# A change to a kernel

A Trainium2 kernel in raw Bass for eight cores. Each change is traced through the code before it is run; then its result is given, and at the end why.

## The inputs

From the reference program:

~~~python
kernel_name = 'mk_recurrent_d1_jaxref_4096_84cf19'
def setup_inputs(seed: int = 0):
    np.random.seed(seed)
    _w = jnp.asarray
    def _L0_attn_setup():
        import math
        import jax, jax.numpy as jnp
        import numpy as np
        NUM_HEADS = 32
        HIDDEN = 4096
        HEAD_DIM = HIDDEN // NUM_HEADS
        NEG_INF = -1e+30
        def _alibi_slopes(n: int) -> jnp.ndarray:
            cp2 = 2 ** math.floor(math.log2(n))
            base = 2.0 ** (-2.0 ** (-(math.log2(cp2) - 3)))
            slopes = base ** np.arange(1, cp2 + 1, dtype=np.float64)
            if cp2 != n:
                extra_base = 2.0 ** (-2.0 ** (-(math.log2(2 * cp2) - 3)))
                rem = min(cp2, n - cp2)
                extra = extra_base ** np.arange(1, 1 + 2 * rem, 2, dtype=np.float64)
                slopes = np.concatenate([slopes, extra])
            return jnp.asarray(slopes, dtype=jnp.float32)
        key = jax.random.key(seed)
        k1, k2, k3 = jax.random.split(key, 3)
        B, S = (2, 2048)
        hidden_states = jax.random.normal(k1, (B, S, HIDDEN), dtype=jnp.float32)
        Wqkv = jax.random.normal(k2, (HIDDEN, NUM_HEADS * HEAD_DIM + 2 * HEAD_DIM), dtype=jnp.float32) * 0.02
        Wo = jax.random.normal(k3, (HIDDEN, HIDDEN), dtype=jnp.float32) * 0.02
        return {'hidden_states': hidden_states, 'Wqkv': Wqkv, 'Wo': Wo}
    _L0_attn_in = _L0_attn_setup()
    def _L0_ffn_setup():
        import jax, jax.numpy as jnp
        import numpy as np
        HIDDEN = 4096
        INTER = 11008
        SPARSITY = 0.5
        def _ternary_weight(key, out_dim, in_dim, sparsity):
            k_mask, k_sign = jax.random.split(key)
            nonzero = jax.random.bernoulli(k_mask, 1.0 - sparsity, (out_dim, in_dim))
            sign = jnp.where(jax.random.bernoulli(k_sign, 0.5, (out_dim, in_dim)), 1.0, -1.0)
            return (nonzero * sign).astype(jnp.float32)
        key = jax.random.key(seed)
        kx, kg, ku, kd, ksg, ksu, ksd = jax.random.split(key, 7)
        x = jax.random.normal(kx, (4, 2048, HIDDEN), dtype=jnp.float32)
        Wg = _ternary_weight(kg, INTER, HIDDEN, SPARSITY)
        Wu = _ternary_weight(ku, INTER, HIDDEN, SPARSITY)
        Wd = _ternary_weight(kd, HIDDEN, INTER, SPARSITY)
        ag = jax.random.uniform(ksg, (INTER,), dtype=jnp.float32, minval=0.5, maxval=1.5) / np.sqrt(HIDDEN)
        au = jax.random.uniform(ksu, (INTER,), dtype=jnp.float32, minval=0.5, maxval=1.5) / np.sqrt(HIDDEN)
        ad = jax.random.uniform(ksd, (HIDDEN,), dtype=jnp.float32, minval=0.5, maxval=1.5) / np.sqrt(INTER)
        return {'x': x, 'Wg': Wg, 'Wu': Wu, 'Wd': Wd, 'ag': ag, 'au': au, 'ad': ad}
    _L0_ffn_in = _L0_ffn_setup()
    _d = {
        "L0_attn_hidden_states": _L0_attn_in["hidden_states"],
        "L0_attn_Wqkv": _L0_attn_in["Wqkv"],
        "L0_attn_Wo": _L0_attn_in["Wo"],
        "L0_ffn_Wg": _L0_ffn_in["Wg"],
        "L0_ffn_Wu": _L0_ffn_in["Wu"],
        "L0_ffn_Wd": _L0_ffn_in["Wd"],
        "L0_ffn_ag": _L0_ffn_in["ag"],
        "L0_ffn_au": _L0_ffn_in["au"],
        "L0_ffn_ad": _L0_ffn_in["ad"],
    }
    _x0 = _d["L0_attn_hidden_states"]
    _d["L0_attn_hidden_states"] = jax.random.normal(jax.random.fold_in(jax.random.key(seed), 1), (2, 4096, 4096), dtype=_x0.dtype)
    del _x0
    return _d
~~~

## The kernel

This version passes the check below. Parts that the changes do not touch are left out, as marked.

~~~python
import math
from contextlib import ExitStack
import numpy as np
import concourse.bass as bass
import concourse.mybir as mybir
from concourse.bass_utils import run_bass_kernel_spmd
F32 = mybir.dt.float32
BF16 = mybir.dt.bfloat16
AF = mybir.ActivationFunctionType
ALU = mybir.AluOpType
AX = mybir.AxisListType
B, S, HID, NH, DH, INTER = 2, 4096, 4096, 32, 128, 11008
HC = HID // 128
IC = INTER // 128
NBLK = S // 128
OWN = 32
TQ = NBLK * OWN
OTH = 128 - OWN
SCALE = 1.0 / math.sqrt(DH)
EPS = 1e-5
NEG = -1e30
NU = 2 * NH
SLOTS = 32
BOFF = 6
WOFF = BOFF + 4
RING = 4
TAIL = 5
FIRST = 12
LNM = 14
def _alibi_slopes(n=NH):
    cp2 = 2 ** math.floor(math.log2(n))
    base = 2.0 ** (-(2.0 ** (-(math.log2(cp2) - 3))))
    slopes = base ** np.arange(1, cp2 + 1, dtype=np.float64)
    if cp2 != n:
        extra_base = 2.0 ** (-(2.0 ** (-(math.log2(2 * cp2) - 3))))
        rem = min(cp2, n - cp2)
        extra = extra_base ** np.arange(1, 1 + 2 * rem, 2, dtype=np.float64)
        slopes = np.concatenate([slopes, extra])
    return slopes.astype(np.float64)
SLOPES = _alibi_slopes()
NCH = (16, 32)
def width(half, c):
    return 512 - 32 * (c - 16 * half) if c >= 16 * half else 512
UOFF = ([], [])
UTOT = []
# ... lines 46 to 51 left out
def cum(n):
    return 48 * (n // 2) + 16 * (n % 2)
def rcum(n):
    return 12 * (n // 2) + 4 * (n % 2)
def slot_chunk(n, t):
    if n < 0 or n >= NU:
        return None
    if n % 2 == 1:
        return t
    return t // 2 if t % 2 == 0 else None
M = {}
_c = 16512
def _put(name, nbytes):
    global _c
    M[name] = _c
    _c = (_c + nbytes + 31) // 32 * 32
# ... lines 68 to 89 left out
M["xtile"] = 101760
# ... lines 91 to 106 left out
WDP = ((0, 22), (22, 44), (44, 65), (65, 86))
HLOADS = [("hA", 0, 10), ("hA", 10, 20), ("hA", 20, 30), ("hA", 30, 40),
          ("hB", 40, 49), ("hB", 49, 58),
          ("hC", 58, 67), ("hC", 67, 76), ("hC", 76, 86)]
S_BK = (4, 5)
PV_BK, RS_BK = 6, 7
def main_items():
    ffn = [(kind, ic) for ic in range(IC) for kind in ("g", "u")]
    items, done = ffn[:FIRST] + [("q", 0)], FIRST
    start = 32 * (FIRST + 1)
    total = 32 * (len(ffn) + NH - TAIL) - start
    for h in range(1, NH):
        at = start + int(total * (2 * h - 0.7) / (NU + 1.3))
        upto = (at // 32 - 1 - h) // 2 * 2
        items += ffn[done:upto] + [("q", h)]
        done = upto
    return items + ffn[done:]
ITEMS = main_items()
NPAIR = 32 * len(ITEMS)
def other_runs(x):
    runs, o = [], 256 * x
    while o < 256 * (x + 1):
        blk, r = o // OTH, o % OTH
        n = min(OTH - r, 256 * (x + 1) - o)
        whole = (256 * (x + 1) - o) // OTH
        if r == 0 and whole > 1:
            runs.append((o - 256 * x, whole * OTH, blk, 0, whole))
            o += whole * OTH
        else:
            runs.append((o - 256 * x, n, blk, r, 1))
            o += n
    return runs
def x_buf(i):
    return i % 3 if i < 8 else i % 2
def x_turn(i):
    return sum(x_buf(j) == x_buf(i) for j in range(i + 1))
def x_after(i):
    return next((j for j in range(i + 1, 32) if x_buf(j) == x_buf(i)), None)
def s_banks(sched):
    uses = [ev for ev in sched if ev[0] in ("a", "top", "spr", "cmb")]
    return uses, {use: k for k, use in enumerate(uses)}
def schedule():
    ev = []
    pos, released, pending = 0, 0, []
    def main(upto):
        nonlocal pos
        if upto > pos:
            ev.append(("m", pos, upto))
            pos = upto
    def release():
        nonlocal released
        if pending:
            ev.append(("gate", pending.pop()))
        while released < pos // 32:
            if ITEMS[released][0] == "u" and pending:
                ev.append(("gate", pending.pop()))
            ev.append(("rel", released))
            if ITEMS[released][0] == "g":
                pending.append(released)
            released += 1
    def turn(i, pairs, last):
        for g in range(8):
            if g == 7 and i + 1 < 32:
                ev.append(("ln", i + 1))
            ev.append(("tr", i, g))
            release()
            main(pos + (pairs if g < 7 else last))
    ev.append(("ln", 0))
    for i in range(8):
        ev.append(("nm", i))
        if i >= 4:
            ev.append(("mh", (i - 4) // 2, 0, 16 * (i % 2), 16 * (i % 2) + 16))
        turn(i, 0, 0)
        if i in (3, 7):
            ev.append(("kv", i // 4))
    ev.append(("mh", 0, 1, 0, 32))
    ev.append(("mh", 1, 1, 0, 32))
    pos = 64
    for i in range(8, 32):
        ev.append(("nm", i))
        turn(i, 1, LNM - 7)
        if i % 2 == 1:
            ev.append(("kv", 2 + (i - 8) // 2))
    for q in range(8):
        ev.append(("vt", q))
        main(pos + 1)
    main(32 * (FIRST + 1))
    release()
    last = 32 * (NU + 1) + WOFF + 5
    plan, cost, cols = [], [], []
    for g in range(last):
        p, t = g // 32, g % 32
        head, mid, tail, w, pe = [], [], [], 350, 0
        wn, wc = (g - WOFF) // 32 - 1, slot_chunk((g - WOFF) // 32 - 1, (g - WOFF) % 32)
        if t == WOFF % 32 and 1 <= p - 1 <= NU:
            head += [("pvc", p - 2), ("rh", p - 2)]
        c = slot_chunk(p, t)
        if c is not None:
            head.append(("a", p, c))
            w += 350 + int(1.04 * width(p % 2, c))
            pe += width(p % 2, c)
        if g >= 1:
            c0 = slot_chunk((g - 1) // 32, (g - 1) % 32)
            if c0 is not None:
                mid.append(("g", (g - 1) // 32, c0))
        if t == 0 and p % 2 == 0 and p // 2 + 1 < NH and p < NU:
            mid.append(("hb", p // 2 + 1))
        if t == 3 and 1 <= p <= NU:
            mid.append(("mx", p - 1))
            w += 1300
        if t == WOFF + 1 and 1 <= p - 1 <= NU:
            mid.append(("rl", p - 2))
            w += 700
        if t == WOFF + 4 and 1 <= p - 1 <= NU:
            mid.append(("nrm", p - 2))
            w += 4200
        bn, bc = (g - BOFF) // 32 - 1, slot_chunk((g - BOFF) // 32 - 1, (g - BOFF) % 32)
        if bc is not None:
            mid.append(("b", bn, bc))
            w += 160 + int(1.04 * width(bn % 2, bc))
# ... lines 227 to 250 left out
    for (before, behind), w, pe in zip(plan, cost, cols):
# ... lines 252 to 264 left out
def build_nc():
    nc = bass.Bass("TRN2", target_bir_lowering=False)
    def din(name, shape):
        return nc.dram_tensor(name, shape, F32, kind="ExternalInput").ap()
# ... lines 269 to 272 left out
    wkv4 = din("wkv4", [2, 128, HC, 128])
# ... lines 274 to 283 left out
    outT = nc.dram_tensor("outT", [HC, 128, TQ], F32, kind="ExternalOutput").ap()
    h_d = nc.dram_tensor("h_d", [IC, 128, TQ], BF16, kind="Internal").ap()
    at_d = nc.dram_tensor("at_d", [NH, 128, TQ], BF16, kind="Internal").ap()
    s_d = nc.dram_tensor("s_d", [HC, 128, TQ], F32, kind="Internal").ap()
    def sb(name, shape, dt, at=None, off=0):
        return nc.alloc_sbuf_tensor_at(name, shape, dt, offset=M[at or name] + off).ap()
    ones_bf = sb("ones_bf", [128, 128], BF16)
# ... lines 291 to 299 left out
    mv = sb("mv", [128, 2, 2], F32)
    varp = sb("varp", [128, 2, 1], F32)
    lcol = sb("lcol", [128, 2, 1], F32)
    rstd = sb("rstd", [128, 2, 1], F32)
# ... lines 304 to 306 left out
    xn = sb("xn", [128, HC, TQ], BF16)
# ... lines 308 to 320 left out
    i32 = sb("i32", [128, 128], BF16)
    wring = sb("wring", [128, RING, HC, 128], BF16)
    sgs = sb("sgs", [128, 2, 512], F32)
    hst = sb("hst", [128, 2, TQ], BF16)
    xtile = [sb(f"xtile{i}", [128, HID], F32, at="xtile", off=i * 16384) for i in (0, 1)]
    xtile.append(sb("xtile2", [128, HID], F32, at="xcv"))
    xntok = sb("xntok", [128, HID], BF16)
    vT = sb("vT", [128, S], BF16)
    wkv = sb("wkv", [128, 2, HC, 128], BF16)
    xcv = sb("xcv", [128, HC, 256], BF16)
    atT = sb("atT", [128, NH, TQ], BF16)
    wo = sb("wo", [128, 2, HC, 128], BF16)
# ... lines 333 to 338 left out
    sE = sb("sE", [128, 2, 512], F32)
    xE = sb("xE", [128, 2, 512], F32)
    def hview(ic, half):
        reg = "hA" if ic < 40 else "hB" if ic < 58 else "hC"
        t, o = hreg[reg]
        return t[:, ic - o, 512 * half:512 * half + 512]
    ktv = ktsb.rearrange("d (j r) -> d j r", r=128)
    vTv = vT.rearrange("d (j r) -> d j r", r=128)
    P = nc.alloc_psum_tensor("P", [128, 8, 512], F32).ap()
    est = ExitStack()
    SM = {}
    names = ["c0", "c1", "c2", "c3", "c4", "c5", "c6", "c7", "ones",
             "x0", "x1", "x2", "bs", "mvs", "stat", "ln", "rstd", "xn", "trp", "trev", "wkv", "kv",
             "kve", "vtp", "vte",
             "qt", "skp", "s", "u", "mk", "ac", "acc", "tm", "mxr", "mh", "mx",
             "mbp", "mbe", "w", "p", "pv", "rs", "pvc", "rh", "rl", "rt", "cbe", "rz", "at", "atd",
             "w0", "w1", "w2", "w3", "fm", "sil", "gg", "cs", "h", "hd0", "hd1",
             "atl", "wo0", "wo1", "om", "oa", "ob", "sd0", "sd1",
             "wd0", "wd1", "wd2", "wd3", "ea", "dm", "gE", "gs", "o", "sl0", "sl1",
             "xl0", "xl1", "out0", "out1"]
    names += [f"hl{j}" for j in range(len(HLOADS))]
    for s_ in names:
        SM[s_] = est.enter_context(nc.semaphore("s_" + s_))
    sched = schedule()
    s_uses, s_turn = s_banks(sched)
    def s_bank(*use):
        return P[:, S_BK[s_turn[use] % 2], :]
    with nc.Block() as block:
        @block.sync
        def _(q):
# ... lines 369 to 372 left out
            def x_load(i):
                src = (x_own[i * 128:(i + 1) * 128, :] if i < 8
                       else x_oth[(i - 8) * 128:(i - 7) * 128, :])
                q.dma_start(xtile[x_buf(i)][:], src).then_inc(SM[f"x{x_buf(i)}"], 16)
            def at_store(m):
                q.wait_ge(SM["at"], m + 1)
                q.dma_start(at_d[m // 2, :, 512 * (m % 2):512 * (m % 2) + 512], at[:]
                            ).then_inc(SM["atd"], 16)
                if m == NU - 1:
                    q.wait_ge(SM["atd"], 16 * NU)
                    q.wait_ge(SM["pv"], cum(NU))
                    q.wait_ge(SM["rs"], rcum(NU))
                    for j in range(8):
                        q.dma_start(atT[:, 4 * j:4 * j + 4, :],
                                    at_d[4 * j:4 * j + 4, :, :].rearrange("h d t -> d h t")
                                    ).then_inc(SM["atl"], 16)
            def h_store(ic):
                q.wait_ge(SM["h"], ic + 1)
                q.dma_start(h_d[ic, :, :], hst[:, ic % 2, :]).then_inc(SM[f"hd{ic % 2}"], 16)
            x_load(0)
            x_load(1)
            x_load(2)
            for ev in sched:
                if ev[0] == "nm" and x_after(ev[1]) is not None:
                    q.wait_ge(SM["xn"], ev[1] + 1)
                    x_load(x_after(ev[1]))
                elif ev[0] == "nrm":
                    at_store(ev[1])
                elif ev[0] == "rel" and ITEMS[ev[1]][0] == "u":
                    h_store(ITEMS[ev[1]][1])
            q.wait_ge(SM["hd0"], 16 * 43)
            q.wait_ge(SM["hd1"], 16 * 43)
            q.wait_ge(SM["fm"], len(ITEMS))
            for j, (reg, lo, hi) in enumerate(HLOADS[:6]):
                t, o = hreg[reg]
                q.dma_start(t[:, lo - o:hi - o, :],
                            h_d[lo:hi, :, :].rearrange("c p t -> p c t")
                            ).then_inc(SM[f"hl{j}"], 16)
            for oc in range(HC):
                q.wait_ge(SM["oa"], oc + 1)
                q.wait_ge(SM["ob"], oc + 1)
                q.dma_start(s_d[oc, :, :], sst[:, oc % 2, :]).then_inc(SM[f"sd{oc % 2}"], 16)
            for j, (reg, lo, hi) in enumerate(HLOADS):
                if j >= 6:
                    t, o = hreg[reg]
                    q.dma_start(t[:, lo - o:hi - o, :],
                                h_d[lo:hi, :, :].rearrange("c p t -> p c t")
                                ).then_inc(SM[f"hl{j}"], 16)
            q.wait_ge(SM["sd0"], 16 * 16)
# ... lines 422 to 431 left out
                                ).then_inc(SM[f"sl{half}"], 16)
                    if e >= 2:
                        q.wait_ge(SM[f"out{half}"], 16 * oc)
                    q.dma_start(xE[:, half, :], x_ownT[oc, :, 512 * half:512 * half + 512]
                                ).then_inc(SM[f"xl{half}"], 16)
            q.wait_ge(SM["out0"], 16 * HC)
            q.wait_ge(SM["out1"], 16 * HC)
        @block.gpsimd
        def _(g):
            g.dma_start(I_bf[:], ident[:, :]).then_inc(SM["c6"], 16)
            g.wait_ge(SM["x1"], 16)
            for f in range(2):
                g.dma_start(wkv[:, f, :, :], wkv4[f, :, :, :]).then_inc(SM["wkv"], 16)
            for k, (kind, idx) in enumerate(ITEMS):
                if k == 0:
                    g.wait_ge(SM["x0"], 32)
                elif k == 2:
                    g.wait_ge(SM["x0"], 48)
                elif k >= RING:
                    g.wait_ge(SM["fm"], k - RING + 1)
                src = {"q": wq4, "g": wg4, "u": wu4}[kind][idx, :, :, :]
                g.dma_start(wring[:, k % RING, :, :], src).then_inc(SM[f"w{k % RING}"], 16)
            g.wait_ge(SM["at"], NU)
            for oc in range(HC):
                if oc >= 2:
                    g.wait_ge(SM["om"], oc - 1)
                g.dma_start(wo[:, oc % 2, :, :], wo4[oc, :, :, :]
                            ).then_inc(SM[f"wo{oc % 2}"], 16)
            g.wait_ge(SM["om"], HC)
            for oc in range(HC):
                for pc, (lo, hi) in enumerate(WDP):
                    if oc >= 1:
                        g.wait_ge(SM["dm"], 4 * (oc - 1) + pc + 1)
                    g.dma_start(wd[:, pc, 0:hi - lo, :], wd4[oc, :, lo:hi, :]
                                ).then_inc(SM[f"wd{pc}"], 16)
        @block.tensor
        def _(t):
            t.wait_ge(SM["c6"], 16)
            t.wait_ge(SM["c0"], 16)
            t.wait_ge(SM["ones"], 3)
            def tr(i, g):
                k = 8 * i + g
                t.wait_ge(SM["xn"], i + 1)
                if k >= 2:
                    t.wait_ge(SM["trev"], k - 1)
                for c in range(4):
                    cc = 4 * g + c
                    ins = t.matmul(P[:, S_BK[k % 2], c * 128:(c + 1) * 128],
                                   xntok[:, cc * 128:(cc + 1) * 128], I_bf[:],
                                   start=True, stop=True)
                ins.then_inc(SM["trp"], 1)
            def kv(x):
                t.wait_ge(SM["wkv"], 32)
                t.wait_ge(SM["trev"], 32 * (x + 1) if x < 2 else 64 + 16 * (x - 1))
                if x >= 1:
                    t.wait_ge(SM["kve"], 2 * x)
                for f in range(2):
                    for cc in range(HC):
                        if x < 2:
                            out = P[:, (PV_BK, RS_BK)[f], :]
                            rhs = xn[:, cc, 512 * x:512 * x + 512]
                        else:
                            out = P[:, (PV_BK, RS_BK)[f], 0:256]
                            rhs = xcv[:, cc, :]
                        ins = t.matmul(out, wkv[:, f, cc, :], rhs,
                                       start=(cc == 0), stop=(cc == HC - 1))
                    ins.then_inc(SM["kv"], 1)
            def vt(q):
                t.wait_ge(SM["kve"], 28)
                if q >= 2:
                    t.wait_ge(SM["vte"], q - 1)
                else:
                    t.wait_ge(SM["trev"], 256)
                for c in range(4):
                    j = 4 * q + c
                    ins = t.matmul(P[:, S_BK[q % 2], c * 128:(c + 1) * 128],
                                   vT[:, j * 128:(j + 1) * 128], I_bf[:], start=True, stop=True)
                ins.then_inc(SM["vtp"], 1)
            def main_half(k, half, lo, hi):
                if lo == 0:
                    t.wait_ge(SM[f"w{k % RING}"], 16)
                    t.wait_ge(SM["trev"], 32 * (half + 1))
                for cc in range(lo, hi):
                    ins = t.matmul(P[:, 2 * k + half, :], wring[:, k, cc, :],
                                   xn[:, cc, 512 * half:512 * half + 512],
                                   start=(cc == 0), stop=(cc == HC - 1))
                if half == 1 and hi == HC:
                    ins.then_inc(SM["fm"], 1)
            def main(lo, hi):
                for p in range(lo, hi):
                    k, cc = p // 32, p % 32
                    st = 2 * (k % 2)
                    if cc == 0:
                        t.wait_ge(SM[f"w{k % RING}"], 16 * (k // RING + 1))
                        if k >= 2:
                            kind, idx = ITEMS[k - 2]
                            t.wait_ge(SM[{"q": "qt", "g": "gg", "u": "h"}[kind]], idx + 1)
                    for half in range(2):
                        ins = t.matmul(P[:, st + half, :], wring[:, k % RING, cc, :],
                                       xn[:, cc, 512 * half:512 * half + 512],
                                       start=(cc == 0), stop=(cc == HC - 1))
                    if cc == HC - 1:
                        ins.then_inc(SM["fm"], 1)
            def take_bank(*use):
                k = s_turn[use]
                if k >= 2:
# ... lines 538 to 542 left out
                    elif prev[0] == "spr":
                        t.wait_ge(SM["mbe"], prev[1] + 1)
                    else:
                        t.wait_ge(SM["cbe"], prev[1] + 1)
                return s_bank(*use)
            def score(n, c):
                h, half = n // 2, n % 2
                N = width(half, c)
                if c == 0:
                    t.wait_ge(SM["qt"], h + 1)
                    if n == 0:
                        t.wait_ge(SM["vte"], 8)
                bank = take_bank("a", n, c)
                t.matmul(bank[:, 0:N], ktsb[:, c * 128:(c + 1) * 128],
                         qt[:, h % 2, 512 * half + 512 - N:512 * half + 512],
                         start=True, stop=True).then_inc(SM["s"], 1)
            def weigh(n, c):
                half = n % 2
                N = width(half, c)
                first, last_c = c == 0, c == NCH[half] - 1
                t.wait_ge(SM["p"], cum(n) + c + 1)
                if first and n >= 1:
                    t.wait_ge(SM["pvc"], n)
                pr = pb[half][:, 2 * UOFF[half][c]:2 * UOFF[half][c] + N]
                t.matmul(P[:, PV_BK, 512 - N:512], vk[:, c, :], pr, start=first, stop=last_c
                         ).then_inc(SM["pv"], 1)
            def row_sums(n, r):
# ... lines 570 to 572 left out
                work = [(c, c % 4, r == 0 and (half == 1 or c == 0), ones_bf[:, 0:32])
                        for c in range(4 * r, 4 * r + 4)]
                if half == 0 and r == 0:
                    work[1:1] = [(0, g, True, zz[:]) for g in (1, 2, 3)]
                for c, g, first, wts in work:
                    N = width(half, c)
                    o = 2 * UOFF[half][c]
                    ins = t.matmul(P[32 * g:32 * g + 32, RS_BK, 512 - N:512], wts,
                                   pb[half][:, o:o + N], start=first, stop=(c >= NCH[half] - 4))
                ins.then_inc(SM["rs"], 1)
            def combine(n):
                t.wait_ge(SM["rl"], n + 1)
                bank = take_bank("cmb", n)
                t.matmul(bank, i32[:], at[:], start=True, stop=False)
                t.matmul(bank, i32[:], rlo[:], start=False, stop=True).then_inc(SM["rt"], 1)
            def top(n):
                t.wait_ge(SM["acc"], n + 1)
                bank = take_bank("top", n)
                for b in range(4):
                    ins = t.transpose(bank[:, b * 128:(b + 1) * 128],
                                      acc[:, n % 2, b * 128:(b + 1) * 128], idf[:])
                ins.then_inc(SM["tm"], 1)
            def spread(n):
                t.wait_ge(SM["mx"], n + 1)
                bank = take_bank("spr", n)
                for b in range(4):
                    o = bank[:, b * 128:(b + 1) * 128]
                    t.matmul(o, mhi[:, b:b + 1].to_broadcast([128, 128]), I_bf[:],
                             start=True, stop=False)
                    ins = t.matmul(o, mlo[:, b:b + 1].to_broadcast([128, 128]), I_bf[:],
                                   start=False, stop=True)
                ins.then_inc(SM["mbp"], 1)
            for ev in sched:
                if ev[0] == "tr":
                    tr(ev[1], ev[2])
                elif ev[0] == "kv":
                    kv(ev[1])
                elif ev[0] == "vt":
                    vt(ev[1])
                elif ev[0] == "mh":
                    main_half(*ev[1:])
                elif ev[0] == "m":
                    main(ev[1], ev[2])
                elif ev[0] == "a":
                    score(ev[1], ev[2])
                elif ev[0] == "top":
                    top(ev[1])
                elif ev[0] == "spr":
                    spread(ev[1])
                elif ev[0] == "cmb":
                    combine(ev[1])
                elif ev[0] == "w":
                    weigh(ev[1], ev[2])
# ... lines 626 to 630 left out
            for oc in range(HC):
                t.wait_ge(SM[f"wo{oc % 2}"], 16 * (oc // 2 + 1))
                if oc >= 4:
                    t.wait_ge(SM["oa"], oc - 3)
                    t.wait_ge(SM["ob"], oc - 3)
                for cc in range(NH):
                    for half in range(2):
                        ins = t.matmul(P[:, (2 * oc + half) % 8, :], wo[:, oc % 2, cc, :],
                                       atT[:, cc, 512 * half:512 * half + 512],
                                       start=(cc == 0), stop=(cc == NH - 1))
                ins.then_inc(SM["om"], 1)
            t.wait_ge(SM["oa"], HC)
            t.wait_ge(SM["ob"], HC)
            first_ic = {lo: j for j, (_, lo, _) in enumerate(HLOADS)}
            for oc in range(HC):
                if oc >= 4:
                    t.wait_ge(SM["gE"], 2 * oc - 6)
                for pc, (lo, hi) in enumerate(WDP):
                    t.wait_ge(SM[f"wd{pc}"], 16 * (oc + 1))
                    for ic in range(lo, hi):
                        if oc == 0 and ic in first_ic:
                            t.wait_ge(SM[f"hl{first_ic[ic]}"], 16)
                        for half in range(2):
                            ins = t.matmul(P[:, 2 * (oc % 4) + half, :], wd[:, pc, ic - lo, :],
                                           hview(ic, half), start=(ic == 0), stop=(ic == IC - 1))
                            if ic == IC - 1 and half == 0:
                                ins.then_inc(SM["ea"], 1)
                    ins.then_inc(SM["dm"], 1)
        @block.vector
        def _(v):
# ... lines 661 to 666 left out
            nac = [0]
            def ln(i):
                v.wait_ge(SM[f"x{x_buf(i)}"], 16 * x_turn(i))
                for j in range(8):
                    ins = v.bn_stats(bst[:, i % 2, j * 6:(j + 1) * 6],
                                     xtile[x_buf(i)][:, j * 512:(j + 1) * 512])
                ins.then_inc(SM["bs"], 1)
                v.wait_ge(SM["bs"], i + 1)
                v.bn_aggr(mv[:, i % 2, :], bst[:, i % 2, :]).then_inc(SM["mvs"], 1)
                v.wait_ge(SM["mvs"], i + 1)
                v.tensor_scalar_add(varp[:, i % 2, :], mv[:, i % 2, 1:2], EPS
                                    ).then_inc(SM["stat"], 1)
            def nm(i):
                v.wait_ge(SM["rstd"], i + 1)
                if i >= 1:
                    v.wait_ge(SM["trp"], 8 * i)
                v.tensor_scalar(xntok[:], xtile[x_buf(i)][:], mv[:, i % 2, 0:1],
                                rstd[:, i % 2, 0:1], ALU.subtract, ALU.mult
                                ).then_inc(SM["xn"], 1)
            def head_bias(h):
                v.tensor_scalar(skp[:, h % 2, :], kpos[:], float(SLOPES[h]), None, ALU.mult
                                ).then_inc(SM["skp"], 1)
            def shift(n, c):
                half = n % 2
                N = width(half, c)
                o = UOFF[half][c]
                if c == 0:
                    v.wait_ge(SM["mbe"], n + 1)
                    v.wait_ge(SM["ac"], cum(n + 1))
                v.tensor_tensor(ub[half][:, o:o + N], ub[half][:, o:o + N],
                                mb[:, n % 2, 512 - N:512], ALU.subtract).then_inc(SM["w"], 1)
            def masked(n, c):
                o = UOFF[n % 2][c]
                v.wait_ge(SM["u"], cum(n) + c + 1)
                v.tensor_tensor(ub[n % 2][:, o:o + OWN], ub[n % 2][:, o:o + OWN], mask[:],
                                ALU.add).then_inc(SM["mk"], 1)
            def greatest(n, c):
                half = n % 2
                N = width(half, c)
# ... lines 706 to 710 left out
                if c == 0:
                    if n >= 2:
                        v.wait_ge(SM["tm"], n - 1)
                    ins = v.tensor_copy(acc[:, n % 2, :], ub[half][:, o:o + N])
                else:
                    v.wait_ge(SM["ac"], nac[0])
                    ins = v.tensor_tensor(acc[:, n % 2, 512 - N:512],
                                          acc[:, n % 2, 512 - N:512], ub[half][:, o:o + N],
                                          ALU.max)
                ins.then_inc(SM["ac"], 1)
                nac[0] += 1
                if c == NCH[half] - 1:
                    v.wait_ge(SM["ac"], nac[0])
                    v.nop().then_inc(SM["acc"], 1)
            def top(n):
                v.wait_ge(SM["tm"], n + 1)
                if n >= 1:
                    v.wait_ge(SM["mbp"], n)
                v.tensor_reduce(mx[:], s_bank("top", n).rearrange("p (b k) -> p b k", k=128),
                                AX.X, ALU.max).then_inc(SM["mxr"], 1)
                v.wait_ge(SM["mxr"], n + 1)
                v.tensor_copy(mhi[:], mx[:]).then_inc(SM["mh"], 1)
                v.wait_ge(SM["mh"], n + 1)
                v.tensor_tensor(mlo[:], mx[:], mhi[:], ALU.subtract).then_inc(SM["mx"], 1)
            def sums_low(m):
                v.wait_ge(SM["rh"], m + 1)
                v.tensor_tensor(rlo[:], P[:, RS_BK, :], at[:], ALU.subtract
                                ).then_inc(SM["rl"], 1)
            def norm(m):
                v.wait_ge(SM["cbe"], m + 1)
                v.reciprocal(rz[:], rz[:]).then_inc(SM["rz"], 1)
                v.wait_ge(SM["rz"], m + 1)
                v.wait_ge(SM["pvc"], m + 1)
                v.tensor_tensor(at[:], pvs[:], rz[:], ALU.mult).then_inc(SM["at"], 1)
            def gate(k, ic):
                st = 2 * (k % 2)
                v.wait_ge(SM["sil"], ic + 1)
                v.scalar_tensor_tensor(sgs[:, :, :], sgs[:, :, :], 1.0, P[:, st:st + 2, :],
                                       ALU.add, ALU.mult).then_inc(SM["gg"], 1)
            def ffn(k, ic):
                st = 2 * (k % 2)
                v.wait_ge(SM["fm"], k + 1)
                v.wait_ge(SM["gg"], ic + 1)
                if ic >= 2:
                    v.wait_ge(SM[f"hd{ic % 2}"], 16 * (ic // 2))
                v.scalar_tensor_tensor(hst[:, ic % 2, :].rearrange("p (b k) -> p b k", k=512),
                                       P[:, st:st + 2, :], au_t[:, ic:ic + 1],
                                       sgs[:, :, :], ALU.mult, ALU.mult
                                       ).then_inc(SM["h"], 1)
            v.wait_ge(SM["c1"], 16)
            v.wait_ge(SM["c2"], 16)
            v.tensor_scalar(ag_t[:], ag_t[:], 0.5, None, ALU.mult).then_inc(SM["cs"], 1)
            v.wait_ge(SM["cs"], 1)
            v.tensor_tensor(au_t[:], au_t[:], ag_t[:], ALU.mult).then_inc(SM["cs"], 1)
            v.wait_ge(SM["cs"], 2)
            head_bias(0)
            for ev in sched:
                if ev[0] == "ln":
                    ln(ev[1])
                elif ev[0] == "nm":
                    nm(ev[1])
                elif ev[0] == "k":
                    masked(ev[1], ev[2])
                elif ev[0] == "g":
                    greatest(ev[1], ev[2])
                elif ev[0] == "hb":
                    head_bias(ev[1])
                elif ev[0] == "b":
                    shift(ev[1], ev[2])
                elif ev[0] == "mx":
                    top(ev[1])
                elif ev[0] == "rl":
                    sums_low(ev[1])
                elif ev[0] == "nrm":
                    norm(ev[1])
                elif ev[0] == "gate":
                    gate(ev[1], ITEMS[ev[1]][1])
                elif ev[0] == "rel" and ITEMS[ev[1]][0] == "u":
                    ffn(ev[1], ITEMS[ev[1]][1])
            for oc in range(HC):
# ... lines 791 to 802 left out
                v.wait_ge(SM[f"xl{half}"], 16 * (oc + 1))
                v.tensor_tensor(xE[:, half, :], xE[:, half, :], sE[:, half, :], ALU.add
                                ).then_inc(SM["o"], 1)
        @block.scalar
        def _(s):
            s.wait_ge(SM["cs"], 2)
            s.wait_ge(SM["c3"], 16)
            def ln(i):
                s.wait_ge(SM["stat"], i + 1)
                s.activation(lcol[:, i % 2, :], varp[:, i % 2, :], AF.Ln).then_inc(SM["ln"], 1)
                s.wait_ge(SM["ln"], i + 1)
                if i >= 2:
                    s.wait_ge(SM["xn"], i - 1)
                s.activation(rstd[:, i % 2, :], lcol[:, i % 2, :], AF.Exp, scale=-0.5
                             ).then_inc(SM["rstd"], 1)
            def tr(i, g):
                k = 8 * i + g
                s.wait_ge(SM["trp"], k + 1)
                if i < 8:
                    dst = xn[:, 4 * g:4 * g + 4, i * 128:(i + 1) * 128]
                else:
                    x = (i - 8) // 2
                    if x >= 1 and i % 2 == 0 and g == 0:
                        s.wait_ge(SM["kv"], 2 * (x + 2))
                    dst = xcv[:, 4 * g:4 * g + 4, 128 * (i % 2):128 * (i % 2) + 128]
                s.activation(dst, P[:, S_BK[k % 2], :].rearrange("p (c t) -> p c t", t=128),
                             AF.Copy).then_inc(SM["trev"], 1)
            def kv(x):
                for f, dst in ((0, ktv), (1, vTv)):
                    s.wait_ge(SM["kv"], 2 * x + f + 1)
                    bk = (PV_BK, RS_BK)[f]
                    if x < 2:
                        d = dst[:, 16 * x:16 * x + 16, 0:OWN]
                        src = P[:, bk, :].rearrange("d (j r) -> d j r", r=OWN)
                        ins = s.activation(d, src, AF.Copy)
                    else:
                        for first, n, blk, r, nb in other_runs(x - 2):
                            d = dst[:, blk:blk + nb, OWN + r:OWN + r + n // nb]
                            src = P[:, bk, first:first + n].rearrange("d (j r) -> d j r", j=nb)
                            ins = s.activation(d, src, AF.Copy)
                    ins.then_inc(SM["kve"], 1)
            def vt(q):
                s.wait_ge(SM["vtp"], q + 1)
                s.activation(vk[:, 4 * q:4 * q + 4, :],
                             P[:, S_BK[q % 2], :].rearrange("p (c d) -> p c d", d=128),
                             AF.Copy).then_inc(SM["vte"], 1)
            def qt_out(k, h):
                s.wait_ge(SM["fm"], k + 1)
                if h >= 2:
                    s.wait_ge(SM["s"], 48 * (h - 1))
                s.activation(qt[:, h % 2, :].rearrange("p (b k) -> p b k", k=512),
                             P[:, 2 * (k % 2):2 * (k % 2) + 2, :], AF.Copy,
                             scale=SCALE).then_inc(SM["qt"], 1)
            def biased(n, c):
                h, half = n // 2, n % 2
                N = width(half, c)
                o = UOFF[half][c]
                s.wait_ge(SM["s"], cum(n) + c + 1)
                if c == 0:
                    s.wait_ge(SM["skp"], h + 1)
                if n >= 2:
                    s.wait_ge(SM["pv"], cum(n - 2) + c + 1)
                    s.wait_ge(SM["rs"], rcum(n - 2) + c // 4 + 1)
                s.activation(ub[half][:, o:o + N], s_bank("a", n, c)[:, 0:N], AF.Identity,
                             bias=skp[:, h % 2, c:c + 1]).then_inc(SM["u"], 1)
            def expo(n, c):
                half = n % 2
                N = width(half, c)
                o = UOFF[half][c]
                s.wait_ge(SM["w"], cum(n) + c + 1)
                s.activation(pb[half][:, 2 * o:2 * o + N], ub[half][:, o:o + N], AF.Exp
                             ).then_inc(SM["p"], 1)
            def weighed(m):
                s.wait_ge(SM["pv"], cum(m + 1))
                if m >= 1:
                    s.wait_ge(SM["at"], m)
                s.activation(pvs[:], P[:, PV_BK, :], AF.Copy).then_inc(SM["pvc"], 1)
            def sums_high(m):
                s.wait_ge(SM["rs"], rcum(m + 1))
                if m >= 1:
                    s.wait_ge(SM["atd"], 16 * m)
                s.activation(at[:], P[:, RS_BK, :], AF.Copy).then_inc(SM["rh"], 1)
            def sums_out(m):
                s.wait_ge(SM["rt"], m + 1)
                s.activation(rz[:], s_bank("cmb", m), AF.Copy).then_inc(SM["cbe"], 1)
            def spread(n):
                s.wait_ge(SM["mbp"], n + 1)
                s.activation(mb[:, n % 2, :], s_bank("spr", n), AF.Copy).then_inc(SM["mbe"], 1)
            def ffn(k, ic):
                st = 2 * (k % 2)
                s.wait_ge(SM["fm"], k + 1)
                if ic >= 1:
                    s.wait_ge(SM["h"], ic)
                s.activation(sgs[:, :, :], P[:, st:st + 2, :], AF.Tanh,
                             scale=ag_t[:, ic:ic + 1]).then_inc(SM["sil"], 1)
            for ev in sched:
                if ev[0] == "ln":
                    ln(ev[1])
                elif ev[0] == "tr":
                    tr(ev[1], ev[2])
                elif ev[0] == "kv":
                    kv(ev[1])
                elif ev[0] == "vt":
                    vt(ev[1])
                elif ev[0] == "a":
                    biased(ev[1], ev[2])
                elif ev[0] == "b":
                    expo(ev[1], ev[2])
                elif ev[0] == "pvc":
# ... lines 912 to 916 left out
                elif ev[0] == "spr":
                    spread(ev[1])
                elif ev[0] == "rel" and ITEMS[ev[1]][0] == "q":
                    qt_out(ev[1], ITEMS[ev[1]][1])
                elif ev[0] == "rel" and ITEMS[ev[1]][0] == "g":
                    ffn(ev[1], ITEMS[ev[1]][1])
            for oc in range(HC):
# ... lines 924 to 928 left out
            for e in range(2 * HC):
                oc, half = e // 2, e % 2
                if half == 0:
                    s.wait_ge(SM["ea"], oc + 1)
                else:
                    s.wait_ge(SM["dm"], 4 * oc + 4)
                if e >= 1:
# ... lines 936 to 943 left out
def _rows(c):
    b, p = c // 4, c % 4
    blk = 128 * np.arange(NBLK)[:, None]
    own = blk + OWN * p + np.arange(OWN)[None, :]
    rest = np.concatenate([np.arange(OWN * p), np.arange(OWN * (p + 1), 128)])
    return b, own.reshape(-1), (blk + rest[None, :]).reshape(-1)
# ... lines 950 to 956 left out
    def lay(a):
        return np.ascontiguousarray(a)
# ... lines 959 to 985 left out
def _unstage(c, oT):
    b, own, _ = _rows(c)
    return oT.reshape(HID, TQ).T, b, own
def kernel(**inputs):
    in_maps = _stage(inputs)
    nc = build_nc()
    res = run_bass_kernel_spmd(nc, in_maps, core_ids=list(range(8)))
    y = np.empty((B, S, HID), np.float32)
    for c in range(8):
        rows, b, own = _unstage(c, res.results[c]["outT"])
        y[b, own] = rows
    return y
~~~

## The check

Each version is built for the chip and then run in the instruction-level simulator with its race detector on. The run must end, and the outputs must be finite and agree with the reference within bounds. A version can fail by a data race, a semaphore race, a deadlock, NaN or inf, wrong values, a read of memory that it has not written, or a refusal by the build. The simulator fills memory that was never written with NaN and refuses most reads of bytes that still belong to an earlier tile. The race detector takes semaphore waits and drains, with what follows from them, as order. Queue order serves between TensorE's matmuls and transposes, except in the row-tile case below; on another engine it does not order a compute instruction's write after an earlier compute instruction's read, whatever the distance. It also counts as data races, when nothing orders them, two engines on one PSUM bank and 32-partition quadrant, reads included; two matmuls from different row tiles of one tiling mode into one bank and quadrant; and two Pool instructions in which different Q7 cores both read or both write the same 16 partitions, the cores being counted from each operand's start partition. A wait on an engine's compute instruction covers its earlier compute instructions. Most reads of SBUF or PSUM bytes last written under another tensor's name are refused, padding included.

## Change 1, to the kernel above

~~~diff
--- before.py
+++ after.py
@@ -25,8 +25,8 @@
 WOFF = BOFF + 4
 RING = 4
 TAIL = 5
-FIRST = 12
-LNM = 14
+FIRST = 14
+LNM = 20
 def _alibi_slopes(n=NH):
     cp2 = 2 ** math.floor(math.log2(n))
     base = 2.0 ** (-(2.0 ** (-(math.log2(cp2) - 3))))
@@ -164,29 +164,39 @@
             if ITEMS[released][0] == "g":
                 pending.append(released)
             released += 1
-    def turn(i, pairs, last):
+    def turn(i, behind):
+        ev.append(("nm", i, 0))
+        ev.append(("nm", i, 1))
+        if i + 1 < 32:
+            ev.append(("ln", i + 1))
         for g in range(8):
-            if g == 7 and i + 1 < 32:
-                ev.append(("ln", i + 1))
+            if i >= 8 and g == 4 and i + 1 < 32:
+                ev.append(("dev", i + 1))
             ev.append(("tr", i, g))
             release()
-            main(pos + (pairs if g < 7 else last))
+            behind(g)
+        if i < 8:
+            ev.append(("dev", i + 1))
+    def keys_values(x, first, per):
+        def behind(g):
+            for j in range(first + g * per, first + (g + 1) * per, 4):
+                ev.append(("kvp", x, j // 32, j % 32, j % 32 + 4))
+            if first + (g + 1) * per == 64:
+                ev.append(("kv", x))
+        return behind
+    def pairs(g):
+        main(pos + (2 if g < 7 else LNM - 14))
     ev.append(("ln", 0))
+    ev.append(("dev", 0))
     for i in range(8):
-        ev.append(("nm", i))
-        if i >= 4:
-            ev.append(("mh", (i - 4) // 2, 0, 16 * (i % 2), 16 * (i % 2) + 16))
-        turn(i, 0, 0)
-        if i in (3, 7):
-            ev.append(("kv", i // 4))
-    ev.append(("mh", 0, 1, 0, 32))
-    ev.append(("mh", 1, 1, 0, 32))
-    pos = 64
+        turn(i, keys_values(0, 32 * (i - 5), 4) if i in (5, 6) else lambda g: None)
     for i in range(8, 32):
-        ev.append(("nm", i))
-        turn(i, 1, LNM - 7)
+        turn(i, keys_values(1, 0, 8) if i == 8 else pairs)
         if i % 2 == 1:
-            ev.append(("kv", 2 + (i - 8) // 2))
+            x = 2 + (i - 8) // 2
+            ev.append(("kvp", x, 0, 0, 32))
+            ev.append(("kvp", x, 1, 0, 32))
+            ev.append(("kv", x))
     for q in range(8):
         ev.append(("vt", q))
         main(pos + 1)
@@ -393,8 +403,8 @@
             x_load(1)
             x_load(2)
             for ev in sched:
-                if ev[0] == "nm" and x_after(ev[1]) is not None:
-                    q.wait_ge(SM["xn"], ev[1] + 1)
+                if ev[0] == "nm" and ev[2] == 1 and x_after(ev[1]) is not None:
+                    q.wait_ge(SM["xn"], 2 * ev[1] + 2)
                     x_load(x_after(ev[1]))
                 elif ev[0] == "nrm":
                     at_store(ev[1])
@@ -443,11 +453,9 @@
             for f in range(2):
                 g.dma_start(wkv[:, f, :, :], wkv4[f, :, :, :]).then_inc(SM["wkv"], 16)
             for k, (kind, idx) in enumerate(ITEMS):
-                if k == 0:
-                    g.wait_ge(SM["x0"], 32)
-                elif k == 2:
-                    g.wait_ge(SM["x0"], 48)
-                elif k >= RING:
+                if k < RING:
+                    g.wait_ge(SM[f"x{k % 2}"], 48 + 16 * (k // 2))
+                else:
                     g.wait_ge(SM["fm"], k - RING + 1)
                 src = {"q": wq4, "g": wg4, "u": wu4}[kind][idx, :, :, :]
                 g.dma_start(wring[:, k % RING, :, :], src).then_inc(SM[f"w{k % RING}"], 16)
@@ -471,7 +479,7 @@
             t.wait_ge(SM["ones"], 3)
             def tr(i, g):
                 k = 8 * i + g
-                t.wait_ge(SM["xn"], i + 1)
+                t.wait_ge(SM["xn"], 2 * i + 1 + g // 4)
                 if k >= 2:
                     t.wait_ge(SM["trev"], k - 1)
                 for c in range(4):
@@ -480,21 +488,22 @@
                                    xntok[:, cc * 128:(cc + 1) * 128], I_bf[:],
                                    start=True, stop=True)
                 ins.then_inc(SM["trp"], 1)
-            def kv(x):
-                t.wait_ge(SM["wkv"], 32)
-                t.wait_ge(SM["trev"], 32 * (x + 1) if x < 2 else 64 + 16 * (x - 1))
-                if x >= 1:
-                    t.wait_ge(SM["kve"], 2 * x)
-                for f in range(2):
-                    for cc in range(HC):
-                        if x < 2:
-                            out = P[:, (PV_BK, RS_BK)[f], :]
-                            rhs = xn[:, cc, 512 * x:512 * x + 512]
-                        else:
-                            out = P[:, (PV_BK, RS_BK)[f], 0:256]
-                            rhs = xcv[:, cc, :]
-                        ins = t.matmul(out, wkv[:, f, cc, :], rhs,
-                                       start=(cc == 0), stop=(cc == HC - 1))
+            def kv(x, f, lo, hi):
+                if lo == 0:
+                    t.wait_ge(SM["wkv"], 16 * (f + 1))
+                    t.wait_ge(SM["trev"], 32 * (x + 1) if x < 2 else 64 + 16 * (x - 1))
+                    if x >= 1:
+                        t.wait_ge(SM["kve"], 2 * x - 1 + f)
+                for cc in range(lo, hi):
+                    if x < 2:
+                        out = P[:, (PV_BK, RS_BK)[f], :]
+                        rhs = xn[:, cc, 512 * x:512 * x + 512]
+                    else:
+                        out = P[:, (PV_BK, RS_BK)[f], 0:256]
+                        rhs = xcv[:, cc, :]
+                    ins = t.matmul(out, wkv[:, f, cc, :], rhs,
+                                   start=(cc == 0), stop=(cc == HC - 1))
+                if hi == HC:
                     ins.then_inc(SM["kv"], 1)
             def vt(q):
                 t.wait_ge(SM["kve"], 28)
@@ -507,20 +516,12 @@
                     ins = t.matmul(P[:, S_BK[q % 2], c * 128:(c + 1) * 128],
                                    vT[:, j * 128:(j + 1) * 128], I_bf[:], start=True, stop=True)
                 ins.then_inc(SM["vtp"], 1)
-            def main_half(k, half, lo, hi):
-                if lo == 0:
-                    t.wait_ge(SM[f"w{k % RING}"], 16)
-                    t.wait_ge(SM["trev"], 32 * (half + 1))
-                for cc in range(lo, hi):
-                    ins = t.matmul(P[:, 2 * k + half, :], wring[:, k, cc, :],
-                                   xn[:, cc, 512 * half:512 * half + 512],
-                                   start=(cc == 0), stop=(cc == HC - 1))
-                if half == 1 and hi == HC:
-                    ins.then_inc(SM["fm"], 1)
             def main(lo, hi):
                 for p in range(lo, hi):
                     k, cc = p // 32, p % 32
                     st = 2 * (k % 2)
+                    if p == 0:
+                        t.wait_ge(SM["trev"], 64)
                     if cc == 0:
                         t.wait_ge(SM[f"w{k % RING}"], 16 * (k // RING + 1))
                         if k >= 2:
@@ -605,12 +606,10 @@
             for ev in sched:
                 if ev[0] == "tr":
                     tr(ev[1], ev[2])
-                elif ev[0] == "kv":
-                    kv(ev[1])
+                elif ev[0] == "kvp":
+                    kv(*ev[1:])
                 elif ev[0] == "vt":
                     vt(ev[1])
-                elif ev[0] == "mh":
-                    main_half(*ev[1:])
                 elif ev[0] == "m":
                     main(ev[1], ev[2])
                 elif ev[0] == "a":
@@ -676,11 +675,12 @@
                 v.wait_ge(SM["mvs"], i + 1)
                 v.tensor_scalar_add(varp[:, i % 2, :], mv[:, i % 2, 1:2], EPS
                                     ).then_inc(SM["stat"], 1)
-            def nm(i):
+            def nm(i, p):
                 v.wait_ge(SM["rstd"], i + 1)
                 if i >= 1:
-                    v.wait_ge(SM["trp"], 8 * i)
-                v.tensor_scalar(xntok[:], xtile[x_buf(i)][:], mv[:, i % 2, 0:1],
+                    v.wait_ge(SM["trp"], 8 * i - 4 + 4 * p)
+                v.tensor_scalar(xntok[:, 2048 * p:2048 * p + 2048],
+                                xtile[x_buf(i)][:, 2048 * p:2048 * p + 2048], mv[:, i % 2, 0:1],
                                 rstd[:, i % 2, 0:1], ALU.subtract, ALU.mult
                                 ).then_inc(SM["xn"], 1)
             def head_bias(h):
@@ -768,7 +768,7 @@
                 if ev[0] == "ln":
                     ln(ev[1])
                 elif ev[0] == "nm":
-                    nm(ev[1])
+                    nm(ev[1], ev[2])
                 elif ev[0] == "k":
                     masked(ev[1], ev[2])
                 elif ev[0] == "g":
@@ -812,7 +812,7 @@
                 s.activation(lcol[:, i % 2, :], varp[:, i % 2, :], AF.Ln).then_inc(SM["ln"], 1)
                 s.wait_ge(SM["ln"], i + 1)
                 if i >= 2:
-                    s.wait_ge(SM["xn"], i - 1)
+                    s.wait_ge(SM["xn"], 2 * i - 2)
                 s.activation(rstd[:, i % 2, :], lcol[:, i % 2, :], AF.Exp, scale=-0.5
                              ).then_inc(SM["rstd"], 1)
             def tr(i, g):
@@ -896,7 +896,7 @@
                 s.activation(sgs[:, :, :], P[:, st:st + 2, :], AF.Tanh,
                              scale=ag_t[:, ic:ic + 1]).then_inc(SM["sil"], 1)
             for ev in sched:
-                if ev[0] == "ln":
+                if ev[0] == "dev":
                     ln(ev[1])
                 elif ev[0] == "tr":
                     tr(ev[1], ev[2])
~~~

### Trace

1. The diff, hunk by hunk.
 - Constants: `FIRST` goes from 12 to 14 and `LNM` from 14 to 20, which touches `ITEMS`, `NPAIR` and the prelude positions.
 - `schedule`: `turn` splits `nm` in two and moves `ln`. It adds `dev` events, replaces `mh`, and cuts `kv` into `kvp` pieces plus a `kv` evacuation event.
 - Sync: the `x_load` wait becomes `2 * ev[1] + 2` on `xn`.
 - GpSimd: the first four `wring` loads wait on `x0`/`x1` at 48 or 64.
 - Tensor: `tr` waits on half counts of `xn`. `kv(x, f, lo, hi)` waits `wkv` at `16 * (f + 1)` and `kve` at `2 * x - 1 + f`, on banks 6 and 7. `main_half` is gone, and `main` waits `trev` 64 at p = 0. The dispatch follows.
 - Vector: `nm(i, p)` covers 2048 columns of `xntok` and waits `trp` at `8 * i - 4 + 4 * p`.
 - Scalar: `ln` waits `xn` at `2 * i - 2` and is driven by `dev`.

2. Positions. Turns 9 to 31 are 23 turns of 7 × 2 + 6 = 20 pairs, so `pos` is 460. The eight `vt` steps make 468, and `main(32 * (FIRST + 1))` carries it to 480. `ITEMS` starts with 14 ffn items and then q0, which ends at 15 × 32 = 480. For h = 1, total is 32·199 − 480 = 5888, `at` is 597 and `upto` is 16, which is even and not below 14. The counts fit. Part of the later planning is left out, so it is not judged.

3. Does the split `xntok` stay safe? Half 0 of tile i waits `trp` 8i − 4, which is `tr(i-1, 3)`, the last reader of columns 0 to 2047. Half 1 waits 8i. For i = 1 these are 4 and 8, and for i = 31 they are 244 and 248. `tr` with g < 4 waits `xn` 2i + 1, and with g ≥ 4 it waits 2i + 2. Reads and writes are ordered on both sides.

4. Small statistics buffers, each with two slots. `ln(i+1)` now follows `nm(i, 1)`.
 - `mv`: its old reader is `nm(i-1)`. `nm(i, 1)` waited `trp` 8i, whose `tr(i-1, 7)` waited `xn` 2i, so both halves of `nm(i-1)` are done.
 - `varp`: its old reader is the Scalar Ln of tile i − 1, covered by the `rstd` wait in `nm`.
 - `rstd`: Exp of tile i waits `xn` 2i − 2, both halves of tile i − 2.
 - `lcol`: Ln of tile i waits `stat` i + 1, raised after `nm(i-1)` saw `rstd` i, so the Exp of tile i − 2 is done.
 - `bst`: the Vector wait on `mvs` covers the earlier `bn_aggr`.

5. Could the new event order deadlock? `dev(i+1)` stands in turn i, after `ln(i+1)` and before `nm(i+1, 0)`. `dev(0)` precedes turn 0, `dev(8)` ends turn 7, and `dev(9)` sits at g = 4 of turn 8. Each wait is met by an event earlier in the schedule. Tile loads are issued after `nm(i, 1)` on the matching buffer: `x_after(6)` is 8 and `x_after(7)` is 9. No cycle appears.

6. GpSimd's early ring waits are k = 0: x0 ≥ 48, k = 1: x1 ≥ 48, k = 2: x0 ≥ 64, k = 3: x1 ≥ 64. The x0 loads are tiles 0, 3, 6, 8, and each is issued only after `nm` consumed the previous one on that buffer. One load per semaphore is in flight, so these thresholds are exact. Tile 9's load needs only `nm(7, 1)`, ahead of the first `main` pair in turn 9. This closes.

7. `main` without `main_half`: at p = 0 the wait `trev` 64 covers all of `xn`, and item k waits `w{k % RING}`. `fm` is raised once per item, items 0 and 1 included. Banks 0 to 3 are reused after `gg`, `h` or `qt`. Order holds.

8. `kvp` trips. Turn 5 gives `keys_values(0, 0, 4)`: f = 0, cc 0 to 31 in pieces of 4. Turn 6 gives first = 32: f = 1, and at g = 7 the end is 64, so `("kv", 0)` follows. Turn 8 has per = 8: g 0 to 3 for f = 0, g 4 to 7 for f = 1, then `("kv", 1)`. Each chain starts with `start=(cc == 0)` in its own bank, 6 or 7, so zero regions do not mix.

9. Evacuation counts. For x = 1, f = 0 waits `kve` 1, which is bank 6 of x = 0 emptied, and f = 1 waits 2, bank 7. For x = 13 they are 25 and 26. Scalar raises `kve` for f = 0 and then f = 1, so the thresholds match. `xcv` reuse waits `kv` 2(x+2), for i = 10 that is 6, raised by both chains of x = 2.

10. The `wkv` wait. The producer is:
 `for f in range(2): g.dma_start(wkv[:, f, :, :], wkv4[f, :, :, :]).then_inc(SM["wkv"], 16)`.
Nothing stands between the two starts, so both DMAs are in flight on one semaphore and together raise it to 32. The old consumer waited for 32, the sum of both. The new one waits `16 * (f + 1)`, so the chain for x = 0, f = 0 starts after `wkv` ≥ 16. Does 16 mean that the f = 0 half has landed?

11. It does not. The Trainium skill's page on DMA states that a DMA's 16 comes from up to 16 engines that finish independently, and that two DMAs in flight sharing a semaphore can pass such a wait on a mixture of their increments. It asks for one semaphore per in-flight slot. Here the value 16 may be eight from f = 0 and eight from f = 1, or come from f = 1 alone. Being on one queue does not help, since the page also denies order between two DMAs there.

12. Could another wait order the f = 0 load before turn 5's matmul? The Tensor waits up to that point are `c6`, `c0`, `ones`, `xn`, `trev` and `wkv`. `xn` leads back to Sync's x loads, and `trev` to Scalar and Tensor. GpSimd waits x1 ≥ 16 before issuing, which orders the issue and not the completion. The first ring wait, `w0`, comes at turn 9, and its load does not wait on `wkv` either. Nothing closes the gap. The f = 1 wait for 32 is sound but comes a turn later.

13. Is a pair of in-flight loads on one semaphore with an intermediate wait found elsewhere in the printed code? `hd0`/`hd1`, `wo0`/`wo1`, `wd{pc}`, `x0` to `x2` and `hl{j}` all hold one transfer at a time per waited threshold. The `atd` wait for 16·m precedes the next store's data. Only `wkv` now breaks the pattern.

14. Weighing. The two-part normalisation, the bank counts and the schedule all close. The fault is the `wkv` ≥ 16 wait that either DMA's increments can meet, present on every schedule because no edge excludes it. The unordered read of `wkv[:, 0]` by the first key matmul is its data-race face. The wait is met first, so the forecast is a semaphore race, with a data race as the nearer alternative.

Verdict before the run: it fails with a semaphore race (chance of passing: 10 in 100).

### Result

The version failed with a semaphore race.

~~~text
SemaphoreRace: PE (I-1886) waits for semaphore $120 s_wkv >= 16, which can be met by Pool (I-911) (incremented it to 16) and also by Pool (I-912) (incremented it to 32): on hardware the wait may pass after either.
~~~

## Trying a fix

Steps 10 to 12 found this fault. I-911 and I-912 are the two Pool loads of `wkv`. The PE wait for 16 in `kv` can be met by increments of either. The repair must count both, 32, before the first key matmul. It undoes only the faulty threshold.

~~~diff
--- before.py
+++ after.py
@@ -491,5 +491,5 @@
             def kv(x, f, lo, hi):
                 if lo == 0:
-                    t.wait_ge(SM["wkv"], 16 * (f + 1))
+                    t.wait_ge(SM["wkv"], 32)
                     t.wait_ge(SM["trev"], 32 * (x + 1) if x < 2 else 64 + 16 * (x - 1))
                     if x >= 1:
~~~

The sum of both loads is 32, so no subset meets the wait, and the reads of both halves of `wkv` follow it. Both loads are issued once `x1` reaches 16, long before turn 5, so no new cycle arises. The split normalisation, `kvp` pieces, `kve` thresholds and ring waits recount correctly. The remaining risk is a second fault behind the first, in the left-out planning that `FIRST` feeds. Chance of passing: 88 in 100.

The patched version passed the check.

The run confirms that waiting for both loads' total cures the fault; the patched version was not run on a chip. It adds more order than needed: the f = 0 chain again waits for the f = 1 load too, so that overlap is given up, while the rest of the change stays. "The repair must count both, 32" is too strong, because a semaphore for each load would also do.

## Why change 1 failed

The Trainium skill's DMA page decides it: a threshold below the total of the loads in flight on one semaphore does not name a load, and a semaphore of its own for each would make it do so. Before the change, `t.wait_ge(SM["wkv"], 32)` protected both halves. A run on a chip could go wrong too: by that page the wait may pass while part of `wkv[:, 0]` is still stale. No chip run is shown.

The trace in hindsight. Steps 10 to 12 decided it.

Step 1 is false in saying that the constants touch `NPAIR`: `len(ITEMS)` is 172 + 32 = 204 with `FIRST` at 12 or 14, so `NPAIR` stays 6528 and only the order of `ITEMS` changes.

Step 6 lists the x0 loads up to tile 8. Tiles 10, 12 and the later even ones follow on the same buffer, each after `nm` has consumed the tile before, so its thresholds stand.

Step 13 holds for the printed lines; the wait on `atl`, which eight loads share, is not printed. The printed `wo` loads wait `om` at `oc - 1`, which for slot oc is the item two before, and that holds. The `SM["hd0"]` stores are issued without a direct wait on the earlier store, but `ffn` waits for that store on `hd{ic % 2}` before it raises the `h` count that the next store waits for, so one is in flight at a time on each of the two semaphores.

The result settles that the intermediate threshold on the shared semaphore is refused, and the patched version shows that the same semaphore passes when the wait takes the total. The pass of the patched version bears out the order that the other steps found in the simulator only. Step 2 left the later planning unjudged, as its lines are left out; the patched version ran through it and passed.

To carry over. When one wait for the total of several in-flight DMAs is cut into waits for partial counts, check that each DMA has its own semaphore, or that the later DMA is issued only after the full count of the earlier one has arrived, because with both in flight a partial count does not say which load has landed.
